# Decoder layer in raw Bass: RWKV scan, context-attention mixing and a dequantised gated FFN, with shared SBUF regions and hand-placed semaphores

A Trainium2 kernel in raw Bass, reviewed for correctness before it was run.

## The reference

~~~python
import numpy as np
import jax
import jax.numpy as jnp
def _softmax(x, axis=-1):
    return jax.nn.softmax(x, axis=axis)
def _gelu(x):
    return jax.nn.gelu(x, approximate=True)
def _silu(x):
    return jax.nn.silu(x)
def _sigmoid(x):
    return jax.nn.sigmoid(x)
def _layernorm(x, axis=-1, eps=1e-05):
    m = jnp.mean(x, axis=axis, keepdims=True)
    v = jnp.var(x, axis=axis, keepdims=True)
    return (x - m) / jnp.sqrt(v + eps)
def _scatter_add(tgt, idx, src, axis=0):
    return tgt.at[idx].add(src)
def _segment_sum(src, seg, n):
    return jax.ops.segment_sum(src, seg, n)
kernel_name = 'mk_decoder_postln_d1_seqx_r8_0f0d08'
def setup_inputs(seed: int=0):
    np.random.seed(seed)
    _w = jnp.asarray
    def _rec_inputs():
        import jax
        import jax.numpy as jnp
        _rk = jax.random.key(seed)
        x = 7.22e-05 + 1 * jax.random.normal(jax.random.fold_in(_rk, 1), (4, 256, 256), jnp.float32)
        _lenS = 256 - jax.random.randint(jax.random.fold_in(_rk, 7), (4,), 0, max(1, 256 // 4) + 1, jnp.int32)
        _lenS2 = 256 - jax.random.randint(jax.random.fold_in(_rk, 8), (4,), 0, max(1, 256 // 4) + 1, jnp.int32)
        _ctx_1024P = jax.random.normal(jax.random.fold_in(_rk, 11), (4, 16, 128), jnp.float32)
        _ctx_1024c = jax.random.dirichlet(jax.random.fold_in(_rk, 511), 0.3 * jnp.ones((16,), jnp.float32), (4, 256))
        _ctx_1024t = jnp.einsum('bsk,bkd->bsd', _ctx_1024c, _ctx_1024P)
        _ctx_1024t = _ctx_1024t * jax.lax.rsqrt(jnp.mean(jnp.square(_ctx_1024t)) + 1e-12) * 0.953939
        ctx_1024 = 2.81802e-05 + 1.00001 * (_ctx_1024t + 0.3 * jax.random.normal(jax.random.fold_in(_rk, 611), (4, 256, 128), jnp.float32))
        return (x, ctx_1024)
    x, ctx_1024 = _rec_inputs()
    def _L0_attn_setup():
        import jax, jax.numpy as jnp
        import numpy as np
        B, T, C, H = (2, 256, 256, 16)
        D = C // H
        EPS = 1e-05
        def _wkv_scan(r, k, v, w, u):
            rT = jnp.moveaxis(r, 1, 0)
            kT = jnp.moveaxis(k, 1, 0)
            vT = jnp.moveaxis(v, 1, 0)
            def step(S, inp):
                r_t, k_t, v_t = inp
                kv = k_t[..., :, None] * v_t[..., None, :]
                o = jnp.einsum('bhi,bhij->bhj', r_t, S + u[None, :, :, None] * kv)
                S = w[None, :, :, None] * S + kv
                return (S, o)
            S0 = jnp.zeros((r.shape[0], H, D, D), r.dtype)
            _, o = jax.lax.scan(step, S0, (rT, kT, vT))
            return jnp.moveaxis(o, 0, 1)
        key = jax.random.key(seed)
        ks = jax.random.split(key, 12)
        return {'x': jax.random.normal(ks[0], (B, T, C), jnp.float32), 'Wr': jax.random.normal(ks[1], (C, C), jnp.float32) * (1.0 / np.sqrt(C)), 'Wk': jax.random.normal(ks[2], (C, C), jnp.float32) * (1.0 / np.sqrt(C)), 'Wv': jax.random.normal(ks[3], (C, C), jnp.float32) * (1.0 / np.sqrt(C)), 'Wg': jax.random.normal(ks[4], (C, C), jnp.float32) * (1.0 / np.sqrt(C)), 'Wo': jax.random.normal(ks[5], (C, C), jnp.float32) * (1.0 / np.sqrt(C)), 'time_decay': jax.random.normal(ks[6], (H, D), jnp.float32), 'time_first': jax.random.normal(ks[7], (H, D), jnp.float32) * 0.1, 'tm_k': jax.random.uniform(ks[8], (C,), jnp.float32, -0.1, 0.1) + 1.0, 'tm_v': jax.random.uniform(ks[9], (C,), jnp.float32, -0.1, 0.1) + 1.0, 'tm_r': jax.random.uniform(ks[10], (C,), jnp.float32, -0.1, 0.1) + 1.0, 'tm_g': jax.random.uniform(ks[11], (C,), jnp.float32, -0.1, 0.1) + 1.0, 'ln_w': jnp.ones((C,), jnp.float32), 'ln_b': jnp.zeros((C,), jnp.float32)}
    _L0_attn_all = _L0_attn_setup()
    _L0_attn_in = {k: v for k, v in _L0_attn_all.items() if k in ('Wr', 'Wk', 'Wv', 'Wg', 'Wo', 'time_decay', 'time_first', 'tm_k', 'tm_v', 'tm_r', 'tm_g', 'ln_w', 'ln_b')}
    del _L0_attn_all
    def _L0_xattn_setup():
        import jax, jax.numpy as jnp
        import numpy as np
        key = jax.random.key(seed)
        ks = jax.random.split(key, 6)
        B, L, N, C, D = (8, 64, 256, 128, 128)
        return {'teacher_logits': jax.random.normal(ks[0], (B, L, N), dtype=jnp.float32), 'teacher_features': jax.random.normal(ks[1], (B, N, C), dtype=jnp.float32), 'Wq': jax.random.normal(ks[2], (D, C), dtype=jnp.float32) * (1.0 / np.sqrt(C)), 'bq': jnp.zeros((D,), dtype=jnp.float32), 'Wk': jax.random.normal(ks[3], (D, C), dtype=jnp.float32) * (1.0 / np.sqrt(C)), 'bk': jnp.zeros((D,), dtype=jnp.float32)}
    _L0_xattn_all = _L0_xattn_setup()
    _L0_xattn_in = {k: v for k, v in _L0_xattn_all.items() if k in ('Wq', 'bq', 'Wk', 'bk')}
    del _L0_xattn_all
    def _L0_ffn_setup():
        import jax, jax.numpy as jnp
        import numpy as np
        BLOCK_SIZE = 32
        HIDDEN_SIZE = 256
        MLP_DIM = 2048
        NVFP4_LUT = jnp.array([0.0, 0.5, 1.0, 1.5, 2.0, 3.0, 4.0, 6.0, 0.0, -0.5, -1.0, -1.5, -2.0, -3.0, -4.0, -6.0], dtype=jnp.float32)
        def dequant_nvfp4(W_packed, scales, block=BLOCK_SIZE):
            N = W_packed.shape[0]
            low = W_packed & 15
            high = W_packed >> 4 & 15
            idx = jnp.stack([low, high], axis=-1).reshape(N, -1)
            vals = NVFP4_LUT[idx]
            K = vals.shape[1]
            vals = vals.reshape(N, K // block, block) * scales[:, :, None]
            return vals.reshape(N, K)
        key = jax.random.key(seed)
        ks = jax.random.split(key, 7)
        x = jax.random.normal(ks[0], (4, 32, HIDDEN_SIZE), dtype=jnp.float32)
        gate_W_packed = jax.random.randint(ks[1], (MLP_DIM, HIDDEN_SIZE // 2), 0, 32, dtype=jnp.int32)
        gate_scales = jax.random.uniform(ks[2], (MLP_DIM, HIDDEN_SIZE // BLOCK_SIZE), dtype=jnp.float32) * 0.1 + 0.001
        up_W_packed = jax.random.randint(ks[3], (MLP_DIM, HIDDEN_SIZE // 2), 0, 32, dtype=jnp.int32)
        up_scales = jax.random.uniform(ks[4], (MLP_DIM, HIDDEN_SIZE // BLOCK_SIZE), dtype=jnp.float32) * 0.1 + 0.001
        down_W_packed = jax.random.randint(ks[5], (HIDDEN_SIZE, MLP_DIM // 2), 0, 32, dtype=jnp.int32)
        down_scales = jax.random.uniform(ks[6], (HIDDEN_SIZE, MLP_DIM // BLOCK_SIZE), dtype=jnp.float32) * 0.1 + 0.001
        return {'x': x, 'gate_W_packed': gate_W_packed, 'gate_scales': gate_scales, 'up_W_packed': up_W_packed, 'up_scales': up_scales, 'down_W_packed': down_W_packed, 'down_scales': down_scales}
    _L0_ffn_all = _L0_ffn_setup()
    _L0_ffn_in = {k: v for k, v in _L0_ffn_all.items() if k in ('gate_W_packed', 'gate_scales', 'up_W_packed', 'up_scales', 'down_W_packed', 'down_scales')}
    del _L0_ffn_all
    return {'x': x, 'ctx_1024': ctx_1024, 'L0_attn_Wr': _L0_attn_in['Wr'], 'L0_attn_Wk': _L0_attn_in['Wk'], 'L0_attn_Wv': _L0_attn_in['Wv'], 'L0_attn_Wg': _L0_attn_in['Wg'], 'L0_attn_Wo': _L0_attn_in['Wo'], 'L0_attn_time_decay': _L0_attn_in['time_decay'], 'L0_attn_time_first': _L0_attn_in['time_first'], 'L0_attn_tm_k': _L0_attn_in['tm_k'], 'L0_attn_tm_v': _L0_attn_in['tm_v'], 'L0_attn_tm_r': _L0_attn_in['tm_r'], 'L0_attn_tm_g': _L0_attn_in['tm_g'], 'L0_attn_ln_w': _L0_attn_in['ln_w'], 'L0_attn_ln_b': _L0_attn_in['ln_b'], 'L0_xattn_Wq': _L0_xattn_in['Wq'], 'L0_xattn_bq': _L0_xattn_in['bq'], 'L0_xattn_Wk': _L0_xattn_in['Wk'], 'L0_xattn_bk': _L0_xattn_in['bk'], 'L0_ffn_gate_W_packed': _L0_ffn_in['gate_W_packed'], 'L0_ffn_gate_scales': _L0_ffn_in['gate_scales'], 'L0_ffn_up_W_packed': _L0_ffn_in['up_W_packed'], 'L0_ffn_up_scales': _L0_ffn_in['up_scales'], 'L0_ffn_down_W_packed': _L0_ffn_in['down_W_packed'], 'L0_ffn_down_scales': _L0_ffn_in['down_scales']}
def reference(x, ctx_1024, L0_attn_Wr, L0_attn_Wk, L0_attn_Wv, L0_attn_Wg, L0_attn_Wo, L0_attn_time_decay, L0_attn_time_first, L0_attn_tm_k, L0_attn_tm_v, L0_attn_tm_r, L0_attn_tm_g, L0_attn_ln_w, L0_attn_ln_b, L0_xattn_Wq, L0_xattn_bq, L0_xattn_Wk, L0_xattn_bk, L0_ffn_gate_W_packed, L0_ffn_gate_scales, L0_ffn_up_W_packed, L0_ffn_up_scales, L0_ffn_down_W_packed, L0_ffn_down_scales):
    import jax
    import jax.numpy as jnp
    def _L0_attn_ref(x, Wr, Wk, Wv, Wg, Wo, time_decay, time_first, tm_k, tm_v, tm_r, tm_g, ln_w, ln_b):
        import jax, jax.numpy as jnp
        import numpy as np
        B, T, C, H = (2, 256, 256, 16)
        D = C // H
        EPS = 1e-05
        def _wkv_scan(r, k, v, w, u):
            rT = jnp.moveaxis(r, 1, 0)
            kT = jnp.moveaxis(k, 1, 0)
            vT = jnp.moveaxis(v, 1, 0)
            def step(S, inp):
                r_t, k_t, v_t = inp
                kv = k_t[..., :, None] * v_t[..., None, :]
                o = jnp.einsum('bhi,bhij->bhj', r_t, S + u[None, :, :, None] * kv)
                S = w[None, :, :, None] * S + kv
                return (S, o)
            S0 = jnp.zeros((r.shape[0], H, D, D), r.dtype)
            _, o = jax.lax.scan(step, S0, (rT, kT, vT))
            return jnp.moveaxis(o, 0, 1)
        Bx, Tx, Cx = x.shape
        xx = jnp.concatenate([x[:, 1:2, :], x[:, :-1, :]], axis=1) - x
        xk = x + xx * tm_k
        xv = x + xx * tm_v
        xr = x + xx * tm_r
        xg = x + xx * tm_g
        r = xr @ Wr.T
        k = xk @ Wk.T
        v = xv @ Wv.T
        g = jax.nn.sigmoid(xg @ Wg.T)
        w = jnp.exp(-jnp.exp(time_decay))
        r = r.reshape(Bx, Tx, H, D)
        k = k.reshape(Bx, Tx, H, D)
        v = v.reshape(Bx, Tx, H, D)
        o = _wkv_scan(r, k, v, w, time_first)
        o = o.reshape(Bx, Tx, Cx)
        y = o * g @ Wo.T
        mu = jnp.mean(y, axis=-1, keepdims=True)
        var = jnp.mean((y - mu) ** 2, axis=-1, keepdims=True)
        return (y - mu) * jax.lax.rsqrt(var + EPS) * ln_w + ln_b
    def _L0_xattn_ref(teacher_logits, teacher_features, Wq, bq, Wk, bk):
        import jax, jax.numpy as jnp
        import numpy as np
        query = jnp.einsum('bnc,dc->bnd', teacher_features, Wq) + bq
        key = jnp.einsum('bnc,dc->bnd', teacher_features, Wk) + bk
        energy = jnp.einsum('bnd,bmd->bnm', query, key)
        attention = jax.nn.softmax(energy, axis=-1)
        x_m = jnp.einsum('bln,bmn->blm', teacher_logits, attention)
        return x_m
    def _L0_ffn_ref(x, gate_W_packed, gate_scales, up_W_packed, up_scales, down_W_packed, down_scales):
        import jax, jax.numpy as jnp
        import numpy as np
        BLOCK_SIZE = 32
        HIDDEN_SIZE = 256
        MLP_DIM = 2048
        NVFP4_LUT = jnp.array([0.0, 0.5, 1.0, 1.5, 2.0, 3.0, 4.0, 6.0, 0.0, -0.5, -1.0, -1.5, -2.0, -3.0, -4.0, -6.0], dtype=jnp.float32)
        def dequant_nvfp4(W_packed, scales, block=BLOCK_SIZE):
            N = W_packed.shape[0]
            low = W_packed & 15
            high = W_packed >> 4 & 15
            idx = jnp.stack([low, high], axis=-1).reshape(N, -1)
            vals = NVFP4_LUT[idx]
            K = vals.shape[1]
            vals = vals.reshape(N, K // block, block) * scales[:, :, None]
            return vals.reshape(N, K)
        B, S, H = x.shape
        xt = x.reshape(B * S, H)
        Wg = dequant_nvfp4(gate_W_packed, gate_scales)
        Wu = dequant_nvfp4(up_W_packed, up_scales)
        Wd = dequant_nvfp4(down_W_packed, down_scales)
        gate = jnp.einsum('th,nh->tn', xt, Wg)
        up = jnp.einsum('th,nh->tn', xt, Wu)
        gelu = jnp.tanh(0.7978845608028654 * (gate + 0.044715 * gate ** 3)) * gate * 0.5 + gate * 0.5
        inter = gelu * up
        out = jnp.einsum('tn,hn->th', inter, Wd)
        return out.reshape(B, S, H)
    x = _layernorm(x + _L0_attn_ref(x, L0_attn_Wr, L0_attn_Wk, L0_attn_Wv, L0_attn_Wg, L0_attn_Wo, L0_attn_time_decay, L0_attn_time_first, L0_attn_tm_k, L0_attn_tm_v, L0_attn_tm_r, L0_attn_tm_g, L0_attn_ln_w, L0_attn_ln_b), axis=-1)
    x = _layernorm(x + _L0_xattn_ref(x, ctx_1024, L0_xattn_Wq, L0_xattn_bq, L0_xattn_Wk, L0_xattn_bk), axis=-1)
    x = _layernorm(x + _L0_ffn_ref(x, L0_ffn_gate_W_packed, L0_ffn_gate_scales, L0_ffn_up_W_packed, L0_ffn_up_scales, L0_ffn_down_W_packed, L0_ffn_down_scales), axis=-1)
    return x
_drawn_inputs = setup_inputs
def setup_inputs(seed=0):
    import zlib
    import numpy as np
    out = dict(_drawn_inputs(seed))
    spreads = {'L0_attn_ln_w': (1.0, 0.2),
     'L0_attn_ln_b': (0.0, 0.1),
     'L0_xattn_bq': (0.0, 0.1),
     'L0_xattn_bk': (0.0, 0.1)}
    factors = {}
    for name, (base, spread) in spreads.items():
        noise = np.random.default_rng([zlib.crc32(name.encode()), seed]).standard_normal(out[name].shape)
        drawn = base * np.exp(spread * noise) if base else spread * noise
        out[name] = jnp.asarray(drawn.astype(out[name].dtype))
    for name, factor in factors.items():
        out[name] = (out[name] * factor).astype(out[name].dtype)
    return out
~~~

## The kernel

A first version; none has passed the check yet.

The kernel runs the whole post-norm decoder layer on one core without spilling intermediates to DRAM. The recurrence becomes one vector scan per value dimension, with one-hot matmuls spreading v over the key lanes and gathering the head sums. FP4 weights are rebuilt as fp16 bit patterns between scan steps, scaled, and split into high and low fp16 halves so that the FFN runs as three-pass fp16 matmuls. A shared `PLAN` interleaves the two 512-token groups on PE, ACT and DVE, and large SBUF regions are reused once their earlier contents are dead.

~~~python
from contextlib import ExitStack
import concourse.bass as bass
from concourse import mybir
ALU = mybir.AluOpType
ACT = mybir.ActivationFunctionType
F32 = mybir.dt.float32
F16 = mybir.dt.float16
I32 = mybir.dt.int32
U16 = mybir.dt.uint16
AX = mybir.AxisListType
RMAX = bass.bass_isa.ReduceOp.max
P = 128
B, T, C = 4, 256, 256
N = B * T
D = 16
HALVES = C // P
TILES = N // P
TB = 512
GROUPS = N // TB
GT = TB // P
MLP = 2048
NT = MLP // P
EPS = 1e-5
X_UP = 2048.0
W_UP = 4096.0
I_DOWN = 2.0 ** -8
CODE_UP = 2.0 ** 14
def decoder_layer(nc, x_chan, x_tok, ctx_chan, w_chan, chan_vecs, ln_vecs, xq_chan, xq_bias,
                  packed, scale_rows_in, scale_rows_out, scale_flat, consts, out):
    with ExitStack() as stack:
        def sb(name, shape, dt=F32):
            return stack.enter_context(nc.sbuf_tensor(name, shape, dt))
        def sem(name):
            return stack.enter_context(nc.semaphore(name))
        region_a = sb("region_a", [P, 8192])
        xT = region_a[:, 0:2048].rearrange("p (h t) -> p h t", h=2)
        xx = region_a[:, 2048:4096].rearrange("p (h t) -> p h t", h=2)
        mix = region_a[:, 4096:8192].rearrange("p (m h t) -> p m h t", m=2, h=2)
        diag = region_a[:, 0:1024]
        bits = region_a[:, 1024:2048].bitcast(U16).rearrange("p (s n) -> p s n", s=2)
        og = region_a[:, 2048:4096].rearrange("p (h t) -> p h t", h=2)
        full = region_a[:, 4096:6144].rearrange("p (s n) -> p s n", s=2)
        xtok = region_a[:, 6144:8192].rearrange("p (n c) -> p n c", n=TILES)
        inter1 = region_a[:, :].bitcast(F16).rearrange("p (m n t) -> p m n t", m=2, n=NT)
        region_b = sb("region_b", [P, 8192])
        vkrg = region_b[:, :].rearrange("p (m h t) -> p m h t", m=4, h=2)
        inter0 = region_b[:, :].bitcast(F16).rearrange("p (m n t) -> p m n t", m=2, n=NT)
        inter = [inter0, inter1]
        region_c = sb("region_c", [P, 8192])
        packed_sb = region_c[:, 0:6144].bitcast(I32).rearrange("p (w n) -> p w n", w=3)
        kv = region_c[:, 0:2048].rearrange("p (s t) -> p s t", s=2)
        state = region_c[:, 2048:5120].rearrange("p (s t) -> p s t", s=3)
        prod = region_c[:, 5120:8192].rearrange("p (s t) -> p s t", s=3)
        x1 = region_c[:, 0:2048].rearrange("p (n c) -> p n c", n=TILES)
        x1T = region_c[:, 2048:4096].rearrange("p (g k t) -> p g k t", g=GROUPS, k=2)
        x2 = region_c[:, 4096:6144].rearrange("p (n c) -> p n c", n=TILES)
        ztmp = region_c[:, 6144:8192].rearrange("p (n c) -> p n c", n=TILES)
        wo = sb("wo", [P, 2, C])
        w16 = sb("w16", [P, 3, 2, 2, 2048], F16)
        wproj = w16[:, 1].rearrange("p e m n -> p (e m n)").bitcast(F32).rearrange(
            "p (m k n) -> p m k n", m=8, k=2)[:, 0:4]
        early = w16[:, 2].rearrange("p e m n -> p (e m n)").bitcast(F32)
        ctxT = early[:, 0:1024]
        queryT = early[:, 1024:2048]
        keyT = early[:, 2048:3072]
        wqk = early[:, 3072:3328].rearrange("p (m n) -> p m n", m=2)
        att = w16[:, 0].rearrange("p e m n -> p (e m n)").bitcast(F32)[:, 0:2048].rearrange(
            "p (n k) -> p n k", n=TILES)
        p16 = sb("p16", [P, 3, 2048], U16)
        scales = sb("scales", [P, 3, 2048])
        x2T16 = scales[:, 0, :].bitcast(F16).rearrange("p (m k t) -> p m k t", m=2, k=2)
        gelu = scales[:, 1, 0:1024].rearrange("p (s t) -> p s t", s=2)
        inter32 = scales[:, 1, 1024:2048].rearrange("p (s t) -> p s t", s=2)
        ff = scales[:, 2, :].rearrange("p (n c) -> p n c", n=TILES)
        attT = sb("attT", [P, 2, TILES, P])
        const = sb("const", [P, 648])
        ident = const[:, 0:128]
        head_sum = const[:, 128:256]
        head_pick = const[:, 256:504]
        head_spread = const[:, 504:632]
        lane = const[:, 632:648]
        bcast = sb("bcast", [P, D, P])
        keep = sb("keep", [P, TB])
        ln = sb("ln", [P, 2, C])
        cvec = sb("cvec", [P, 2, 6])
        decay = sb("decay", [P, 2, 2])
        qkb = sb("qkb", [P, 2])
        flat = sb("flat", [P, 3, P])
        gm = sb("gm", [P, 8, 3])
        smax = sb("smax", [P, 4, TILES])
        lnst = sb("lnst", [P, 2, 6])
        mv = sb("mv", [P, 4, TILES, 2])
        rstd = sb("rstd", [P, 4, TILES])
        eps = sb("eps", [P, 1])
        psA = [stack.enter_context(nc.psum_tensor(f"psA{i}", [P, 1024], F32)) for i in range(2)]
        psO = stack.enter_context(nc.psum_tensor("psO", [P, 1024], F32))
        psW = stack.enter_context(nc.psum_tensor("psW", [P, TB], F32))
        psM = stack.enter_context(nc.psum_tensor("psM", [P, TB], F32))
        gate_ps = [psO[:, 0:TB], psW[:, :]]
        up_ps = [psO[:, TB:1024], psM[:, :]]
        loads = ["const", "xT", "cvec", "wproj", "ctxT", "wqk", "qkb", "packed", "flat", "scales",
                 "wo", "ln", "xtok"]
        loaded = {n: sem("loaded_" + n) for n in loads}
        vec = sem("vec_steps")
        mix_ready = sem("mix_ready")
        p16_ready = sem("p16_ready")
        proj_done = sem("proj_done")
        proj_copied = sem("proj_copied")
        decay_ready = sem("decay_ready")
        act_steps = sem("act_steps")
        gpool = sem("gpool")
        allmax = sem("allmax")
        absmax = sem("absmax")
        gready = sem("gready")
        scale_ready = sem("scale_ready")
        bcast_ready = sem("bcast_ready")
        qk_ps = sem("qk_ps")
        qk_copied = sem("qk_copied")
        energy_done = sem("energy_done")
        negmax_ready = sem("negmax_ready")
        exp_done = sem("exp_done")
        att_ready = sem("att_ready")
        attT_ps = sem("attT_ps")
        attT_copied = sem("attT_copied")
        spread_done = sem("spread_done")
        spread_used = sem("spread_used")
        decay_set = sem("decay_set")
        state_ready = sem("state_ready")
        prod_ready = sem("prod_ready")
        sum_done = sem("sum_done")
        half_read = sem("half_read")
        og_ready = sem("og_ready")
        full_ready = sem("full_ready")
        bits_ready = sem("bits_ready")
        hi_ready = sem("hi_ready")
        lo_ready = sem("lo_ready")
        y_done = sem("y_done")
        var_ready = sem("var_ready")
        sqrt_done = sem("sqrt_done")
        x1_ready = sem("x1_ready")
        z_ready = sem("z_ready")
        zw_ready = sem("zw_ready")
        x1T_ps = sem("x1T_ps")
        x1T_copied = sem("x1T_copied")
        xm_done = sem("xm_done")
        x2_ready = sem("x2_ready")
        x2T_ps = sem("x2T_ps")
        x2hi_ready = sem("x2hi_ready")
        x2lo_ready = sem("x2lo_ready")
        gate_done = sem("gate_done")
        up_done = sem("up_done")
        gelu_done = sem("gelu_done")
        inter_ready = sem("inter_ready")
        ihi_ready = sem("ihi_ready")
        ilo_ready = sem("ilo_ready")
        down_done = sem("down_done")
        ff_ready = sem("ff_ready")
        stored = sem("stored")
        PIECES = [(w, e, f) for w in range(3) for e in range(2) for f in range(2)]
        NP = len(PIECES)
        STEPS = [(h, j) for h in range(HALVES) for j in [None] + list(range(D))]
        SCANS = [(h, j) for h in range(HALVES) for j in range(D)]
        def piece_at(step):
            return (step - 2) // 2 if step >= 2 and step % 2 == 0 and (step - 2) // 2 < NP else None
        PLAN = [("y", 0), ("x1T", 0), ("xm", 0), ("x2T", 0), ("y", 1)]
        PLAN += [("ffn", 0, 0), ("ffn", 0, 1), ("x1T", 1), ("ffn", 0, 2), ("ffn", 0, 3), ("ffn", 0, 4), ("xm", 1),
                 ("ffn", 0, 5), ("ffn", 0, 6), ("ffn", 0, 7), ("ffn", 0, 8), ("x2T", 1)]
        PLAN += [("ffn", 0, n) for n in range(9, NT)] + [("ffn", 1, 0), ("ffn", 1, 1), ("down", 0)]
        PLAN += [("ffn", 1, n) for n in range(2, NT)] + [("down", 1)]
        block = stack.enter_context(nc.Block())
        @block.sync
        def _(sp):
            sp.dma_start(xT, x_chan.rearrange("(h p) t -> p h t", p=P)).then_inc(loaded["xT"], 16)
            sp.dma_start(cvec[:, :, :], chan_vecs.rearrange("(h p) v -> p h v", p=P)).then_inc(loaded["cvec"], 16)
            sp.dma_start(wproj, w_chan[0:4].rearrange("m (k p) n -> p m k n", p=P)).then_inc(loaded["wproj"], 16)
            sp.dma_start(const[:, :], consts).then_inc(loaded["const"], 16)
            sp.dma_start(ctxT, ctx_chan).then_inc(loaded["ctxT"], 16)
            sp.dma_start(wqk, xq_chan.rearrange("m p n -> p m n")).then_inc(loaded["wqk"], 16)
            sp.dma_start(qkb[:, :], xq_bias).then_inc(loaded["qkb"], 16)
            sp.dma_start(wo[:, :, :], w_chan[4].rearrange("(k p) n -> p k n", p=P)).then_inc(loaded["wo"], 16)
            sp.dma_start(ln[:, :, :], ln_vecs.partition_broadcast(P)).then_inc(loaded["ln"], 16)
            sp.wait_ge(proj_done, 8)
            sp.dma_start(xtok, x_tok.rearrange("(n p) c -> p n c", p=P)).then_inc(loaded["xtok"], 16)
            for g in range(GROUPS):
                sp.wait_ge(ff_ready, g + 1)
                sp.dma_start(out[g * TB:(g + 1) * TB].rearrange("(n p) c -> p n c", p=P),
                             ztmp[:, GT * g:GT * g + GT, :]).then_inc(stored, 16)
            sp.wait_ge(stored, 16 * GROUPS)
        @block.scalar
        def _(act):
            act.dma_start(flat[:, :, :], scale_flat.rearrange("w (p n) -> p w n", p=P)).then_inc(loaded["flat"], 16)
            act.dma_start(packed_sb, packed.rearrange("w p n -> p w n")).then_inc(loaded["packed"], 16)
            for w in range(2):
                for k in range(8):
                    act.dma_start(scales[16 * k:16 * k + 16, w, :],
                                  scale_rows_in[w, k:k + 1, :].broadcast_to([16, 2048])).then_inc(loaded["scales"], 16)
            for k in range(8):
                act.dma_start(scales[16 * k:16 * k + 16, 2, :].rearrange("p (c n) -> p c n", c=8),
                              scale_rows_out[:, k, :].partition_broadcast(16)).then_inc(loaded["scales"], 16)
            act.wait_ge(loaded["cvec"], 16)
            act.activation(decay[:, :, 0], cvec[:, :, 4], ACT.Exp).then_inc(act_steps, 1)
            act.wait_ge(act_steps, 1)
            act.activation(decay[:, :, 1], decay[:, :, 0], ACT.Exp, scale=-1.0).then_inc(decay_ready, 1)
            for q in range(8):
                act.wait_ge(proj_done, q + 1)
                act.activation(vkrg[:, q // 2, q % 2, :], psA[q % 2][:, :],
                               ACT.Sigmoid if q >= 6 else ACT.Copy).then_inc(proj_copied, 1)
            act.wait_ge(loaded["qkb"], 16)
            for m, dst in enumerate((queryT, keyT)):
                act.wait_ge(qk_ps, m + 1)
                act.activation(dst, psA[m][:, :], ACT.Identity, bias=qkb[:, m:m + 1]).then_inc(qk_copied, 1)
            act.wait_ge(negmax_ready, 1)
            for n in range(TILES):
                act.activation(att[:, n, :], psA[n // 4][:, (n % 4) * 256:(n % 4) * 256 + 256], ACT.Exp,
                               bias=smax[:, 0, n:n + 1], accum_out=smax[:, 1, n:n + 1]).then_inc(exp_done, 1)
            for i in range(2):
                act.wait_ge(attT_ps, i + 1)
                act.activation(attT[:, :, 4 * i:4 * i + 4, :],
                               psA[i][:, :].rearrange("p (n k q) -> p k n q", n=4, k=2), ACT.Copy)\
                   .then_inc(attT_copied, 1)
            act.wait_ge(gready, 1)
            act.wait_ge(loaded["scales"], 16 * 24)
            for w in range(3):
                act.activation(scales[:, w, :], scales[:, w, :], ACT.Copy, scale=gm[:, 3, w:w + 1])\
                   .then_inc(scale_ready, 1)
            for d, (w, e, f) in enumerate(PIECES):
                act.wait_ge(full_ready, d + 1)
                act.activation(w16[:, w, e, 0, 1024 * f:1024 * f + 1024], full[:, d % 2, :], ACT.Copy)\
                   .then_inc(hi_ready, 1)
            n_sqrt = 0
            for item in PLAN:
                if item[0] == "y":
                    g = item[1]
                    for i in range(2):
                        n_sqrt += 1
                        act.wait_ge(var_ready, n_sqrt)
                        act.activation(rstd[:, i, GT * g:GT * g + GT], mv[:, i, GT * g:GT * g + GT, 1], ACT.Sqrt,
                                       bias=eps[:, 0:1]).then_inc(sqrt_done, 1)
                elif item[0] == "x1T":
                    g = item[1]
                    act.wait_ge(x1T_ps, g + 1)
                    act.activation(x1T[:, g, :, :], psA[g][:, :].rearrange("p (k t) -> p k t", k=2), ACT.Copy)\
                       .then_inc(x1T_copied, 1)
                elif item[0] == "xm":
                    g = item[1]
                    n_sqrt += 1
                    act.wait_ge(var_ready, n_sqrt)
                    act.activation(rstd[:, 2, GT * g:GT * g + GT], mv[:, 2, GT * g:GT * g + GT, 1], ACT.Sqrt,
                                   bias=eps[:, 0:1]).then_inc(sqrt_done, 1)
                elif item[0] == "x2T":
                    g = item[1]
                    act.wait_ge(x2T_ps, g + 1)
                    act.activation(x2T16[:, 0, :, TB * g:TB * g + TB],
                                   psA[g][:, :].rearrange("p (k t) -> p k t", k=2), ACT.Copy, scale=X_UP)\
                       .then_inc(x2hi_ready, 1)
                elif item[0] == "ffn":
                    g, n = item[1:]
                    s = NT * g + n
                    act.wait_ge(gate_done, s + 1)
                    if s >= 2:
                        act.wait_ge(inter_ready, s - 1)
                    act.activation(gelu[:, s % 2, :], gate_ps[s % 2], ACT.Gelu_apprx_tanh, scale=gm[:, 4, 0:1])\
                       .then_inc(gelu_done, 1)
                    act.wait_ge(inter_ready, s + 1)
                    act.activation(inter[g][:, 0, n, :], inter32[:, s % 2, :], ACT.Copy).then_inc(ihi_ready, 1)
                else:
                    g = item[1]
                    n_sqrt += 1
                    act.wait_ge(var_ready, n_sqrt)
                    act.activation(rstd[:, 3, GT * g:GT * g + GT], mv[:, 3, GT * g:GT * g + GT, 1], ACT.Sqrt,
                                   bias=eps[:, 0:1]).then_inc(sqrt_done, 1)
        @block.gpsimd
        def _(pool):
            pool.wait_ge(absmax, 1)
            pool.partition_all_reduce(gm[:, 1, :], gm[:, 0, :], P, RMAX).then_inc(allmax, 1)
            for s, (h, j) in enumerate(SCANS):
                pool.wait_ge(state_ready, 2 * s + 2)
                if s >= 3:
                    pool.wait_ge(sum_done, s - 2)
                pool.tensor_tensor(prod[:, s % 3, :], state[:, s % 3, :], vkrg[:, 2, h, :], ALU.mult)\
                    .then_inc(prod_ready, 1)
                d = piece_at(s)
                if d is not None:
                    w, e, f = PIECES[d]
                    if d == 0:
                        pool.wait_ge(scale_ready, 3)
                    if d >= 2:
                        pool.wait_ge(lo_ready, d - 1)
                        pool.wait_ge(hi_ready, d - 1)
                    pool.wait_ge(bits_ready, d + 1)
                    pool.tensor_tensor(full[:, d % 2, :], bits[:, 0, 0:1024].bitcast(F16),
                                       scales[:, w, 1024 * f:1024 * f + 1024], ALU.mult).then_inc(full_ready, 1)
        @block.tensor
        def _(pe):
            pe.wait_ge(loaded["wproj"], 16)
            for q in range(8):
                pe.wait_ge(mix_ready, q // 2 + 1)
                if q >= 2:
                    pe.wait_ge(proj_copied, q - 1)
                for t in range(2):
                    for k in range(2):
                        mm = pe.matmul(psA[q % 2][:, TB * t:TB * t + TB], wproj[:, q // 2, k, P * (q % 2):P * (q % 2) + P],
                                       mix[:, (q // 2) % 2, k, TB * t:TB * t + TB], start=(k == 0), stop=(k == 1))
                mm.then_inc(proj_done, 1)
            pe.wait_ge(loaded["ctxT"], 16)
            pe.wait_ge(loaded["wqk"], 16)
            for m in range(2):
                pe.wait_ge(proj_copied, 7 + m)
                for t in range(2):
                    mm = pe.matmul(psA[m][:, TB * t:TB * t + TB], wqk[:, m, :], ctxT[:, TB * t:TB * t + TB],
                                   start=True, stop=True)
                mm.then_inc(qk_ps, 1)
            pe.wait_ge(qk_copied, 2)
            for n in range(TILES):
                mm = pe.matmul(psA[n // 4][:, (n % 4) * 256:(n % 4) * 256 + 256], queryT[:, P * n:P * n + P],
                               keyT[:, T * (n // 2):T * (n // 2) + T], start=True, stop=True)
            mm.then_inc(energy_done, 1)
            pe.wait_ge(loaded["const"], 16)
            for i in range(2):
                pe.wait_ge(att_ready, 4 * i + 4)
                for n in range(4):
                    for k in range(2):
                        mm = pe.transpose(psA[i][:, (2 * n + k) * P:(2 * n + k + 1) * P],
                                          att[:, 4 * i + n, P * k:P * k + P], ident)
                mm.then_inc(attT_ps, 1)
            def spread(i):
                h, j = STEPS[i]
                if i < 2:
                    pe.wait_ge(attT_copied, i + 1)
                else:
                    pe.wait_ge(spread_used, i - 1)
                if j is None:
                    pe.wait_ge(mix_ready, 5 + h)
                for t in range(2):
                    lhs, rhs = (head_sum, diag) if j is None else (bcast[:, j, :], vkrg[:, 0, h, :])
                    mm = pe.matmul(psA[i % 2][:, TB * t:TB * t + TB], lhs, rhs[:, TB * t:TB * t + TB],
                                   start=True, stop=True)
                mm.then_inc(spread_done, 1)
            pe.wait_ge(bcast_ready, D)
            spread(0)
            spread(1)
            for s, (h, j) in enumerate(SCANS):
                i = STEPS.index((h, j))
                if j < D - 1:
                    spread(i + 1)
                pe.wait_ge(prod_ready, s + 1)
                if j == 0 and h:
                    pe.wait_ge(half_read, h)
                for t in range(2):
                    mm = pe.matmul(psO[:, TB * t:TB * t + TB], head_pick[:, 8 * (15 - j):8 * (15 - j) + P],
                                   prod[:, s % 3, TB * t:TB * t + TB], start=(j == 0), stop=(j == D - 1))
                mm.then_inc(sum_done, 1)
                if j == D - 1 and h + 1 < HALVES:
                    spread(i + 1)
                    spread(i + 2)
            for item in PLAN:
                if item[0] == "y":
                    g = item[1]
                    pe.wait_ge(loaded["wo"], 16)
                    pe.wait_ge(og_ready, 2)
                    for n in range(GT):
                        for k in range(2):
                            mm = pe.matmul(psA[g][:, n * 256:n * 256 + 256], og[:, k, (GT * g + n) * P:(GT * g + n + 1) * P],
                                           wo[:, k, :], start=(k == 0), stop=(k == 1))
                    mm.then_inc(y_done, 1)
                elif item[0] == "x1T":
                    g = item[1]
                    pe.wait_ge(x1_ready, g + 1)
                    for k in range(2):
                        for n in range(GT):
                            mm = pe.transpose(psA[g][:, k * TB + n * P:k * TB + n * P + P],
                                              x1[:, GT * g + n, P * k:P * k + P], ident)
                    mm.then_inc(x1T_ps, 1)
                elif item[0] == "xm":
                    g = item[1]
                    pe.wait_ge(x1T_copied, g + 1)
                    for n in range(GT):
                        b = (GT * g + n) // 2
                        for k in range(2):
                            mm = pe.matmul(psA[g][:, n * 256:n * 256 + 256], x1T[:, g, k, n * P:n * P + P],
                                           attT[:, k, 2 * b:2 * b + 2, :], start=(k == 0), stop=(k == 1))
                    mm.then_inc(xm_done, 1)
                elif item[0] == "x2T":
                    g = item[1]
                    pe.wait_ge(x2_ready, g + 1)
                    for k in range(2):
                        for n in range(GT):
                            mm = pe.transpose(psA[g][:, k * TB + n * P:k * TB + n * P + P],
                                              x2[:, GT * g + n, k:C:2], ident)
                    mm.then_inc(x2T_ps, 1)
                elif item[0] == "ffn":
                    g, n = item[1:]
                    s = NT * g + n
                    if n == 0:
                        pe.wait_ge(x2lo_ready, g + 1)
                        pe.wait_ge(lo_ready, NP)
                    for w, ps, done, used in ((0, gate_ps, gate_done, gelu_done), (1, up_ps, up_done, inter_ready)):
                        if s >= 2:
                            pe.wait_ge(used, s - 1)
                        passes = [(k, a, b) for k in range(2) for a, b in ((0, 0), (0, 1), (1, 0))]
                        for i, (k, a, b) in enumerate(passes):
                            mm = pe.matmul(ps[s % 2], w16[:, w, k, a, n * P:n * P + P],
                                           x2T16[:, b, k, TB * g:TB * g + TB], start=(i == 0), stop=(i == 5))
                        mm.then_inc(done, 1)
                else:
                    g = item[1]
                    pe.wait_ge(ilo_ready, NT * (g + 1))
                    for n in range(GT):
                        passes = [(m, a, b) for m in range(NT) for a, b in ((0, 0), (0, 1), (1, 0))]
                        for i, (m, a, b) in enumerate(passes):
                            mm = pe.matmul(psA[g][:, n * 256:n * 256 + 256], inter[g][:, a, m, n * P:n * P + P],
                                           w16[:, 2, m % 2, b, (m // 2) * 256:(m // 2) * 256 + 256],
                                           start=(i == 0), stop=(i == len(passes) - 1))
                    mm.then_inc(down_done, 1)
        @block.vector
        def _(dve):
            made = [0]
            def step(ins):
                made[0] += 1
                ins.then_inc(vec, 1)
                return made[0]
            def after(n):
                dve.wait_ge(vec, n)
            step(dve.memset(keep[:, :], 1.0))
            after(made[0])
            for b in range(2):
                step(dve.memset(keep[:, T * b:T * b + 1], 0.0))
            step(dve.memset(eps[:, :], EPS))
            dve.wait_ge(loaded["xT"], 16)
            for h in range(2):
                xb = xT[:, h, :].rearrange("p (b t) -> p b t", b=B)
                xxb = xx[:, h, :].rearrange("p (b t) -> p b t", b=B)
                step(dve.tensor_tensor(xxb[:, :, 1:T], xb[:, :, 0:T - 1], xb[:, :, 1:T], ALU.subtract))
                step(dve.tensor_tensor(xxb[:, :, 0:1], xb[:, :, 1:2], xb[:, :, 0:1], ALU.subtract))
            after(made[0])
            dve.wait_ge(loaded["cvec"], 16)
            for m in range(4):
                if m >= 2:
                    dve.wait_ge(proj_done, 2 * (m - 1))
                for h in range(2):
                    ins = dve.scalar_tensor_tensor(out=mix[:, m % 2, h, :], in0=xx[:, h, :], scalar=cvec[:, h, m:m + 1],
                                                   in1=xT[:, h, :], op0=ALU.mult, op1=ALU.add)
                ins.then_inc(mix_ready, 1)
                if m == 1:
                    dve.wait_ge(loaded["const"], 16)
                    for j in range(D):
                        dve.tensor_scalar(bcast[:, j, :], head_spread, lane[:, j:j + 1], None, ALU.mult)\
                           .then_inc(bcast_ready, 1)
            dve.wait_ge(loaded["flat"], 16)
            dve.tensor_reduce(gm[:, 0, :], flat[:, :, :], AX.X, ALU.max, apply_absolute_value=True).then_inc(absmax, 1)
            dve.wait_ge(loaded["packed"], 16)
            for w in range(3):
                dve.tensor_copy(p16[:, w, :], packed_sb[:, w, :].bitcast(U16)[:, 0:4096:2]).then_inc(p16_ready, 1)
            dve.wait_ge(allmax, 1)
            step(dve.tensor_scalar(gm[:, 1, :], gm[:, 1, :], 2.0 ** -60, None, ALU.max))
            after(made[0])
            step(dve.tensor_scalar(gm[:, 2, :].bitcast(I32), gm[:, 1, :].bitcast(I32), 0x7F800000, None, ALU.bitwise_and))
            after(made[0])
            step(dve.reciprocal(gm[:, 5, :], gm[:, 2, :]))
            after(made[0])
            dve.tensor_scalar(gm[:, 3, :], gm[:, 5, :], W_UP * CODE_UP, None, ALU.mult).then_inc(gready, 1)
            step(dve.tensor_scalar(gm[:, 4, 0:1], gm[:, 2, 0:1], 1.0 / (X_UP * W_UP), None, ALU.mult))
            step(dve.tensor_scalar(gm[:, 4, 1:2], gm[:, 5, 0:1], I_DOWN / (X_UP * W_UP), None, ALU.mult))
            step(dve.tensor_tensor(gm[:, 6, 0:1], gm[:, 2, 0:1], gm[:, 2, 1:2], ALU.mult))
            after(made[0])
            step(dve.tensor_scalar(gm[:, 4, 2:3], gm[:, 6, 0:1], gm[:, 2, 2:3], 1.0 / (I_DOWN * W_UP), ALU.mult, ALU.mult))
            dve.wait_ge(energy_done, 1)
            for i in range(2):
                ins = dve.tensor_reduce(smax[:, 0, 4 * i:4 * i + 4], psA[i][:, :].rearrange("p (n k) -> p n k", n=4),
                                        AX.X, ALU.max, negate=True)
                if i == 0:
                    step(ins)
                    after(made[0])
            ins.then_inc(negmax_ready, 1)
            dve.wait_ge(exp_done, TILES)
            step(dve.reciprocal(smax[:, 2, :], smax[:, 1, :]))
            after(made[0])
            for n in range(TILES):
                dve.tensor_scalar(att[:, n, :], att[:, n, :], smax[:, 2, n:n + 1], None, ALU.mult).then_inc(att_ready, 1)
            dve.wait_ge(decay_ready, 1)
            dve.wait_ge(proj_copied, 8)
            for s in range(2):
                kvb = kv[:, s, :].rearrange("p (b t) -> p b t", b=B)
                step(dve.memset(kvb[:, :, 0:1], 0.0))
            kv_at = {}
            def make_diag(h):
                if h:
                    dve.wait_ge(half_read, h)
                dve.scalar_tensor_tensor(out=diag, in0=vkrg[:, 1, h, :], scalar=cvec[:, h, 5:6],
                                         in1=vkrg[:, 2, h, :], op0=ALU.mult, op1=ALU.mult).then_inc(mix_ready, 1)
            def make_kv(s):
                h, j = SCANS[s]
                i = STEPS.index((h, j))
                dve.wait_ge(spread_done, i + 1)
                kvb = kv[:, s % 2, :].rearrange("p (b t) -> p b t", b=B)
                vb = psA[i % 2][:, :].rearrange("p (b t) -> p b t", b=B)
                kb = vkrg[:, 1, h, :].rearrange("p (b t) -> p b t", b=B)
                dve.tensor_tensor(kvb[:, :, 1:T], vb[:, :, 0:T - 1], kb[:, :, 0:T - 1], ALU.mult).then_inc(spread_used, 1)
                kv_at[s] = i + 1
            def diag_v(h):
                i = STEPS.index((h, None))
                dve.wait_ge(spread_done, i + 1)
                dve.tensor_tensor(diag, psA[i % 2][:, :], vkrg[:, 0, h, :], ALU.mult).then_inc(spread_used, 1)
            make_diag(0)
            diag_v(0)
            step(dve.tensor_scalar(psW[:, :], keep[:, :], decay[:, 0, 1:2], None, ALU.mult))
            decay_at = made[0]
            make_kv(0)
            for s, (h, j) in enumerate(SCANS):
                if s + 1 < len(SCANS) and SCANS[s + 1][0] == h:
                    make_kv(s + 1)
                dve.wait_ge(spread_used, kv_at[s])
                after(decay_at)
                if s >= 3:
                    dve.wait_ge(prod_ready, s - 2)
                for t in range(2):
                    dve.tensor_tensor_scan(state[:, s % 3, TB * t:TB * t + TB], psW[:, :],
                                           kv[:, s % 2, TB * t:TB * t + TB], 0.0, ALU.mult, ALU.add)\
                       .then_inc(state_ready, 1)
                d = piece_at(s)
                if d is not None:
                    if d >= 1:
                        low_part(dve, d - 1, full_ready, hi_ready, lo_ready, w16, full, PIECES)
                    w, e, f = PIECES[d]
                    if d == 0:
                        dve.wait_ge(p16_ready, 3)
                    src = p16[:, w, 1024 * f:1024 * f + 1024]
                    step(dve.tensor_scalar(bits[:, 1, 0:1024], src, 9 - 4 * e, 0x0E00, ALU.logical_shift_left, ALU.bitwise_and))
                    step(dve.tensor_scalar(bits[:, 0, 0:1024], src, 12 - 4 * e, 0x8000, ALU.logical_shift_left, ALU.bitwise_and))
                    after(made[0])
                    dve.tensor_tensor(bits[:, 0, 0:1024], bits[:, 0, 0:1024], bits[:, 1, 0:1024], ALU.bitwise_or)\
                       .then_inc(bits_ready, 1)
                if j == D - 1:
                    dve.wait_ge(sum_done, s + 1)
                    dve.tensor_tensor(og[:, h, :], psO[:, :], diag, ALU.add).then_inc(half_read, 1)
                    dve.wait_ge(half_read, h + 1)
                    dve.tensor_tensor(og[:, h, :], og[:, h, :], vkrg[:, 3, h, :], ALU.mult).then_inc(og_ready, 1)
                    if h + 1 < HALVES:
                        dve.wait_ge(state_ready, 2 * s + 2)
                        step(dve.tensor_scalar(psW[:, :], keep[:, :], decay[:, h + 1, 1:2], None, ALU.mult))
                        decay_at = made[0]
                        make_diag(h + 1)
                        diag_v(h + 1)
                        make_kv(s + 1)
            low_part(dve, NP - 1, full_ready, hi_ready, lo_ready, w16, full, PIECES)
            def stats(i, tiles, srcs):
                for n, src in zip(tiles, srcs):
                    step(dve.bn_stats(lnst[:, n % 2, :], src))
                    after(made[0])
                    ins = dve.bn_aggr(mv[:, i, n, :], lnst[:, n % 2, :])
                    if n != tiles[-1]:
                        step(ins)
                ins.then_inc(var_ready, 1)
            sqrts = [0]
            def scale_rows(i, g):
                sqrts[0] += 1
                dve.wait_ge(sqrt_done, sqrts[0])
                step(dve.reciprocal(rstd[:, i, GT * g:GT * g + GT], rstd[:, i, GT * g:GT * g + GT]))
                after(made[0])
            def normalize(i, n, dst, src):
                return dve.tensor_scalar(dst, src, mv[:, i, n, 0:1], rstd[:, i, n:n + 1], ALU.subtract, ALU.mult)
            dve.wait_ge(loaded["xtok"], 16)
            dve.wait_ge(loaded["ln"], 16)
            for item in PLAN:
                g = item[1]
                tiles = list(range(GT * g, GT * g + GT))
                cols = [psA[g][:, (n % GT) * 256:(n % GT) * 256 + 256] for n in tiles]
                zt = ztmp[:, GT * g:GT * g + GT, :]
                if item[0] == "y":
                    dve.wait_ge(y_done, g + 1)
                    stats(0, tiles, cols)
                    scale_rows(0, g)
                    for n, src in zip(tiles, cols):
                        step(normalize(0, n, ztmp[:, n, :], src))
                    after(made[0])
                    step(dve.tensor_tensor(zt, zt, ln[:, 0:1, :].broadcast_to([P, GT, C]), ALU.mult))
                    after(made[0])
                    step(dve.tensor_tensor(zt, zt, ln[:, 1:2, :].broadcast_to([P, GT, C]), ALU.add))
                    after(made[0])
                    step(dve.tensor_tensor(zt, zt, xtok[:, GT * g:GT * g + GT, :], ALU.add))
                    after(made[0])
                    stats(1, tiles, [ztmp[:, n, :] for n in tiles])
                    scale_rows(1, g)
                    for n in tiles:
                        ins = normalize(1, n, x1[:, n, :], ztmp[:, n, :])
                        if n != tiles[-1]:
                            step(ins)
                    ins.then_inc(x1_ready, 1)
                elif item[0] == "xm":
                    dve.wait_ge(xm_done, g + 1)
                    dve.wait_ge(x1_ready, g + 1)
                    step(dve.tensor_tensor(zt, psA[g][:, :].rearrange("p (n c) -> p n c", n=GT), x1[:, GT * g:GT * g + GT, :], ALU.add))
                    after(made[0])
                    stats(2, tiles, [ztmp[:, n, :] for n in tiles])
                    scale_rows(2, g)
                    for n in tiles:
                        ins = normalize(2, n, x2[:, n, :], ztmp[:, n, :])
                        if n != tiles[-1]:
                            step(ins)
                    ins.then_inc(x2_ready, 1)
                elif item[0] == "x2T":
                    dve.wait_ge(x2hi_ready, g + 1)
                    dve.scalar_tensor_tensor(out=x2T16[:, 1, :, TB * g:TB * g + TB],
                                             in0=psA[g][:, :].rearrange("p (k t) -> p k t", k=2), scalar=X_UP,
                                             in1=x2T16[:, 0, :, TB * g:TB * g + TB], op0=ALU.mult, op1=ALU.subtract)\
                       .then_inc(x2lo_ready, 1)
                elif item[0] == "ffn":
                    n = item[2]
                    s = NT * g + n
                    dve.wait_ge(gelu_done, s + 1)
                    dve.wait_ge(up_done, s + 1)
                    if s >= 2:
                        dve.wait_ge(ilo_ready, s - 1)
                        dve.wait_ge(ihi_ready, s - 1)
                    dve.scalar_tensor_tensor(out=inter32[:, s % 2, :], in0=up_ps[s % 2], scalar=gm[:, 4, 1:2],
                                             in1=gelu[:, s % 2, :], op0=ALU.mult, op1=ALU.mult).then_inc(inter_ready, 1)
                    dve.wait_ge(ihi_ready, s + 1)
                    dve.tensor_tensor(inter[g][:, 1, n, :], inter32[:, s % 2, :], inter[g][:, 0, n, :], ALU.subtract)\
                       .then_inc(ilo_ready, 1)
                elif item[0] == "down":
                    dve.wait_ge(down_done, g + 1)
                    fg = ff[:, GT * g:GT * g + GT, :]
                    step(dve.scalar_tensor_tensor(out=fg.rearrange("p n c -> p (n c)"), in0=psA[g][:, :], scalar=gm[:, 4, 2:3],
                                                  in1=x2[:, GT * g:GT * g + GT, :].rearrange("p n c -> p (n c)"),
                                                  op0=ALU.mult, op1=ALU.add))
                    after(made[0])
                    stats(3, tiles, [ff[:, n, :] for n in tiles])
                    scale_rows(3, g)
                    for n in tiles:
                        ins = normalize(3, n, ztmp[:, n, :], ff[:, n, :])
                        if n != tiles[-1]:
                            step(ins)
                    ins.then_inc(ff_ready, 1)
def low_part(dve, d, full_ready, hi_ready, lo_ready, w16, full, pieces):
    w, e, f = pieces[d]
    dve.wait_ge(full_ready, d + 1)
    dve.wait_ge(hi_ready, d + 1)
    cols = slice(1024 * f, 1024 * f + 1024)
    dve.tensor_tensor(w16[:, w, e, 1, cols], full[:, d % 2, :], w16[:, w, e, 0, cols], ALU.subtract)\
       .then_inc(lo_ready, 1)
def kernel(**inputs):
    import numpy as np
    import concourse.bacc as bacc
    from concourse.bass_utils import run_bass_kernel_spmd
    a = {k: np.asarray(v) for k, v in inputs.items()}
    n, c = N, C
    def hidden_order(w):
        return w.reshape(w.shape[0], 8, P, 2).transpose(0, 1, 3, 2).reshape(w.shape[0], MLP)
    x = a["x"].reshape(n, c)
    gate, up, down = (a[f"L0_ffn_{m}_W_packed"] for m in ("gate", "up", "down"))
    sg, su, sd = (a[f"L0_ffn_{m}_scales"] for m in ("gate", "up", "down"))
    lanes = np.arange(P)
    to_sum = (lanes[:, None] // D == lanes[None, :] % 8).astype(np.float32)
    pick = np.zeros((P, 248), np.float32)
    pick[lanes, 120 + lanes // D] = 1.0
    consts = np.concatenate([np.eye(P, dtype=np.float32), to_sum, pick, to_sum.T,
                             (lanes[:, None] // 8 == np.arange(D)[None, :]).astype(np.float32)], axis=1)
    def dim_major(w):
        return w.reshape(2, 8, D, -1).transpose(0, 2, 1, 3).reshape(c, -1)
    data = {
        "x_chan": x.T,
        "x_tok": x,
        "ctx_chan": a["ctx_1024"].reshape(n, P).T,
        "w_chan": np.stack([dim_major(a["L0_attn_Wv"]).T, a["L0_attn_Wk"].T, a["L0_attn_Wr"].T,
                            dim_major(a["L0_attn_Wg"]).T, dim_major(a["L0_attn_Wo"].T)]),
        "chan_vecs": np.stack([a["L0_attn_tm_" + m] for m in "vkrg"] + [a["L0_attn_time_decay"].reshape(c),
                              a["L0_attn_time_first"].reshape(c)], axis=1),
        "ln_vecs": np.stack([a["L0_attn_ln_w"], a["L0_attn_ln_b"]]),
        "xq_chan": np.stack([a["L0_xattn_Wq"].T, a["L0_xattn_Wk"].T]),
        "xq_bias": np.stack([a["L0_xattn_bq"], a["L0_xattn_bk"]], axis=1),
        "packed": np.stack([hidden_order(gate.T), hidden_order(up.T),
                            down.T.reshape(8, P, c).transpose(1, 0, 2).reshape(P, MLP)]),
        "scale_rows_in": np.stack([hidden_order(sg.T), hidden_order(su.T)]),
        "scale_rows_out": sd.T.reshape(8, 8, c),
        "scale_flat": np.stack([sg.reshape(-1), su.reshape(-1), sd.reshape(-1)]),
        "consts": consts,
    }
    nc = bacc.Bacc("TRN2", target_bir_lowering=False, num_devices=1)
    arrays, args = {}, []
    for name, value in data.items():
        value = np.ascontiguousarray(value)
        arrays[name] = value
        args.append(nc.dram_tensor(name, value.shape, mybir.dt.from_np(value.dtype), kind="ExternalInput").ap())
    args.append(nc.dram_tensor("out", (n, c), F32, kind="ExternalOutput").ap())
    decoder_layer(nc, *args)
    result = run_bass_kernel_spmd(nc, [arrays], core_ids=[0])
    return result.results[0]["out"].reshape(B, T, C)
~~~

## The check

The check is the build for the chip, then a run in the instruction-level simulator with its race detector on. The run must end, and the outputs must be finite and agree with the reference within bounds. The ways it can end:

A. it passes
B. a data race: two accesses to the same memory (SBUF, PSUM or DRAM) that nothing orders, a PSUM bank conflict among them
C. a semaphore race: a wait that different increments can meet, or an increment or clear that is not ordered with a wait and can change what the wait sees
D. deadlock or hang: instructions wait on each other for ever, whether the build finds the cycle, the simulator stops, or the run times out
E. NaN or inf turns up in an output or on the way
F. wrong values: finite, but they differ from the reference by more than the check allows
G. a read of memory that was never written or still holds another tile's data, or an access out of bounds
H. the build refuses the kernel: no space, an operand or instruction that the hardware rules do not allow, or a check of the builder such as low-precision accumulation
I. the chip stops the program with an error

## The review, before the run

**Space.** The SBUF tensors sum to about 211.7 kB per partition, roughly 211.8 kB with padding. The Trainium skill's SBUF page gives about 208 KiB (212,992 B) usable, so they fit with about 1.2 kB spare. PSUM is 2+2+2+1+1 = 8 banks, exactly full. About 68 semaphores are used.

**Projections.** `mix` has two slots, and m≥2 waits `proj_done` 2(m-1), which covers both reads of m-2. `psA[q%2]` is reused after `proj_copied` q-1. `xtok` lands on `mix[:,1]` only after `proj_done` 8. Safe.

**Attention.** Query and key wait `proj_copied` 7 and 8. The exponentials wait `negmax_ready`, and the transposes wait `att_ready` 4i+4, after DVE saw all of `exp_done`. `attT[:, k, 2b:2b+2, :]` gives key by query, as the reference needs.

**Scan ring.**
- DVE consumes spreads in `STEPS` order: diag, kv0 to kv15, diag, kv16 to kv31. Step i waits `spread_used` i-1, which is the release of step i-2.
- At the half boundary PE issues spreads 17 and 18. Step 17 needs `mix_ready` 6, which `make_diag(1)` supplies after `sum_done` 16, already issued. There is no cycle.
- `state[s%3]` waits `prod_ready` s-2 and `prod[s%3]` waits `sum_done` s-2. Both match a ring of three.
- kv slot s+1 is ordered behind scan s-1 through state, prod and the next spread.
- Rewriting `psW` waits `state_ready` 2s+2, and scans wait `after(decay_at)`.
- `psO` is restarted only after `half_read`.

**Weight pieces.**
- They run at s = 2, 4, …, 24, for d = 0..11.
- Low part d-1 waits `full_ready` d before `bits` is rewritten. Pool rewrites `full[d%2]` after `lo_ready` and `hi_ready` d-1. The last low part follows the loop, so `lo_ready` reaches 12.
- From DVE, Pool's piece d itself waits only for bits from step 2d+2 and the low part of d-2. There is no circular wait.

**Aliases.**
- `w16[:,0]` over `att` follows `attT_ps` 2. `w16[:,1]` and `w16[:,2]` follow the projections and energies.
- `inter0` over `vkrg` and `inter1` over `og`/`xtok` follow their last reads through `og_ready`, `gate_done` and `inter_ready`.
- `x2T16`, `gelu` and `ff` over `scales` follow `full_ready` 12.

**FFN.** Gate waits `gelu_done` s-1 and up waits `inter_ready` s-1, for two slots. `inter32` waits `ihi_ready` s-1. Gate and up occupy separate banks, so ACT reads one while PE fills another. `down` waits `ilo_ready` 16(g+1), and `psA[g]` was released by `x2lo_ready`. `var_ready` and `sqrt_done` count 1 to 8 in the same `PLAN` order on both engines.

**Same-engine reads.** The gm chain, the bn_stats pairs, the in-place ztmp steps, the two `og` steps and x1 in `xm` each have a wait. A signal on the last of several instructions relies on in-order completion.

**PSUM flags.** The `psO` groups sit in different banks. Groups sharing a bank of `psA` run one after another, so a later start clears bits of finished sums only.

**Layouts and numerics.** The dim-major v, g and Wo agree with `8*(15-j)` in `head_pick`. Hidden order blk·256+2p+e agrees between gate/up columns and down rows. FP4 codes become fp16 values times 2^-14, undone by `CODE_UP`. Weights reach about 6·1.62·4096 ≈ 39,700, and x2 at most about 32,700, both below the fp16 limit. The factors in `gm[:,4,:]` cancel. The 0.5 code is an fp16 subnormal and must not be flushed.

**Least trusted.** Builder acceptance is the weakest point: the 1.2 kB SBUF margin, `ACT.Copy` with a pointer scale, the three-dimensional moving operand in `xm`, and the reduce options. No line shown contradicts them.

Chances: A 62%, B 9%, C 2%, D 3%, E 3%, F 6%, G 2%, H 12%, I 1%.

Forecast: A

## The result

The version passed the check.

## Why

The pass is one run of one version. The orderings below are read from the code; no run with a part left out is shown, so what each slip would do is not run.

**Spread ring.** The 34 steps share `psA[0]` and `psA[1]`. From i = 2 on, step i waits `pe.wait_ge(spread_used, i - 1)`, and DVE releases steps in the same order: diagonal, 16 values of kv, diagonal, 16 values of kv. The (i-1)th release is step i-2, the last user of that buffer. Waiting i-2 would have let PE write the bank that DVE still read.

**Half boundary.** On PE, `if j < D - 1: spread(i + 1)` stands ahead of the trip's wait on `prod_ready` and its sum matmul. At scan 15, i is 16, so the guard holds back step 17. That step waits `mix_ready` 6. On DVE, `dve.wait_ge(sum_done, s + 1)`, here 16, stands before `make_diag(1)`, which gives the sixth increment. Were step 17 issued at that point, PE would wait for DVE ahead of the matmul for which DVE waits: a deadlock.

**kv slots.** `kv` has two slots, and `make_kv(s+1)` rewrites the slot of scan s-1. It waits for a spread that PE issues only after `prod_ready` s. Pool sends that after `pool.wait_ge(state_ready, 2 * s + 2)` for scan s-1, so both halves of that scan have finished.

**Three-slot rings.** `state[:, s % 3, :]` waits `prod_ready` s-2 and `prod[:, s % 3, :]` waits `sum_done` s-2. Each covers the reader of scan s-3.

**Weight pieces.** Piece d is made at s = 2d+2. `low_part` for d-1 waits `full_ready` d before DVE rewrites `bits`. Pool waits `lo_ready` and `hi_ready` d-1 before it reuses `full[:, d % 2, :]`. The `low_part` call after the loop gives the twelfth `lo_ready`, which PE awaits as `NP`. Without that call, PE would stop at the first FFN item.

**Shared regions.** `inter1` covers `og`, `full` and `xtok`. In `PLAN`, ("y", 1) precedes every ("ffn", 1, n), and ACT writes only after `gate_done`, which PE gives after its own reads of `og` and after its waits for `x2lo_ready` 2 and `lo_ready` 12, so the readers of `xtok` and `full` are finished too. `att` in `w16[:, 0]` is last read by the transposes, and ACT waits `attT_ps` 2 before the first piece.

**Sequence counts.** `var_ready` and `sqrt_done` are plain counters. They pair correctly because ACT and DVE both walk `PLAN`: two per "y", one per "xm", one per "down", eight in all.

**Numbers.** The shifts put the FP4 magnitude in bits 9 to 11 and the sign in bit 15, which gives the code times 2^-14. `CODE_UP` undoes this. The absolute maximum of the scales is cut to a power of two, so a scale divided by it is below 2 and a weight is below 6·2·4096 = 49,152, inside fp16. The factors in `gm[:, 4, :]` undo these divisions, exactly so if `reciprocal` is exact on powers of two. `keep` is zero at columns 0 and 256, so the state restarts at each batch.

**Space.** The tensors sum to 211,708 bytes per partition and PSUM uses all eight banks. The build accepted both.

**Not settled.** The pass does not show how close the outputs came to the bound, or which precautions were needed. It does not isolate the fp16 subnormal that encodes 0.5, or the value of the high and low split.

## On a chip

The Trainium skill's page "ScalarE: Activation LUTs" says that `Exp`, `Sigmoid`, `Sqrt` and `Gelu_apprx_tanh` come from tables that are not fp32-exact, and it measures `exp` up to 165 ULP off. Whether the chip keeps the fp16 subnormals that `bits` feeds to Pool's multiply, and those in the low halves, rests on nothing shown; a run on a chip was not run.

## The review in hindsight

The forecast was right. One step that bore it out was the count through the half boundary: "Step 17 needs `mix_ready` 6, which `make_diag(1)` supplies after `sum_done` 16, already issued." That is a place where a lookahead on PE could have closed a cycle with DVE, and the review closed it by number rather than by the shape of the loop.

The space sum was also worked out, at about 1.2 kB spare, and the build agreed. Its least trusted place was builder acceptance, including the pointer scale on `ACT.Copy` and the three-dimensional moving operand. The pass shows that these were accepted; the pages alone did not prove it.

There are small gaps. The review does not mention the zeros in `keep` that restart the state per batch. It does not mention that `diag_v` overwrites `diag` in place only after `spread_done` for the step that read it. Both lines are sound, but a wrong reset column would have given finite wrong values, and the review has no line that would have caught it. Its claim on kv is correct but terse: "through state, prod and the next spread" leaves the counting to the reader.

## What to carry to other kernels

When one engine issues work ahead of its own pending instruction, look at the trip where the lookahead crosses into a new phase, and check that what it waits for does not depend on that pending instruction. For a ring of k slots, name the trip whose reader must finish and work the wait value out as a number. When regions are shared, list the last reader of each old view on each engine and find the semaphore chain from it to the first writer of the new view on each engine. When several engines use one counter over a mixed schedule, have each of them walk the same list, as `PLAN` does here.
